# A change to a kernel

A Trainium2 kernel in raw Bass. Each change is traced through the code before it is run; then its result is given, and at the end why.

## The inputs

From the reference program:

~~~python
kernel_name = 'mk_xattn_ffn_d2_seqx_r4_d37f6e'
~~~

The reference program's inputs, by name, type and shape:

~~~text
x: float32 [8, 512, 256]
ctx_1024: float32 [8, 512, 256]
L0_xattn_ig_kernel: float32 [768, 4]
L0_xattn_ig_bias: float32 [4]
L0_xattn_fg_kernel: float32 [768, 4]
L0_xattn_fg_bias: float32 [4]
L0_xattn_outnorm_weight: float32 [4, 64]
L0_ffn_w1: float32 [256, 1024]
L0_ffn_b1: float32 [1024]
L0_ffn_w2: float32 [1024, 256]
L0_ffn_b2: float32 [256]
L1_xattn_W_Query: float32 [256, 1024]
L1_xattn_W_Key: float32 [256, 1024]
L1_xattn_W_Value: float32 [256, 1024]
L1_xattn_W_Output: float32 [1024, 256]
L1_xattn_B_Query: float32 [1024]
L1_xattn_B_Key: float32 [1024]
L1_xattn_B_Value: float32 [1024]
L1_xattn_B_Output: float32 [256]
L1_ffn_gate_w: float32 [8, 256]
L1_ffn_w1: float32 [8, 256, 256]
L1_ffn_w2: float32 [8, 256, 256]
~~~

## The kernel

This version passes the check below. Parts that the changes do not touch are left out, as marked.

~~~python
from contextlib import ExitStack
import concourse.bass as bass
from concourse import mybir
F32 = mybir.dt.float32
BF16 = mybir.dt.bfloat16
I32 = mybir.dt.int32
U32 = mybir.dt.uint32
ALU = mybir.AluOpType
ACT = mybir.ActivationFunctionType
AX = mybir.AxisListType
ds = bass.ds
P = 128
B, S, D = 8, 512, 256
N = B * S
TPB = S // P
NT = N // P
DC = D // P
MH, MD = 4, 64
F = 1024
FC = F // P
AH, AD = 16, 64
HP = AH // 2
E, EF = 8, 256
CAP = N // E
CT = CAP // P
ROW = D + E
SPARE = P
# ... lines 28 to 30 left out
def sems(ctx, nc, phase, names):
    return {n: ctx.enter_context(nc.semaphore(f"{phase}_{n}")) for n in names.split()}
def wait_apart(eng, sem, value):
    eng.wait_ge(sem, value)
    eng.nop(nofuse=True)
def norm_batch_dve(dve, s, i, x_all, tmp, wait_free):
    for t in range(TPB):
        ins = dve.bn_stats(tmp["stats"][:, t, :], x_all[:, ds(i * TPB + t, 1), :].rearrange("p a d -> p (a d)"))
    ins.then_inc(s["stats"], 1)
    wait_apart(dve, s["stats"], i + 1)
    for t in range(TPB):
        ins = dve.bn_aggr(tmp["mv"][:, t, :], tmp["stats"][:, t, :])
    ins.then_inc(s["mv"], 1)
    dve.wait_ge(s["mv"], i + 1)
    dve.tensor_scalar(tmp["ve"][:, :], tmp["mv"][:, :, 1], LN_EPS, None, ALU.add).then_inc(s["ve"], 1)
    wait_free()
    dve.wait_ge(s["rstd"], i + 1)
    for t in range(TPB):
        ins = dve.tensor_scalar(tmp["xn"][:, t, :], x_all[:, ds(i * TPB + t, 1), :].rearrange("p a d -> p (a d)"),
                                tmp["mv"][:, t, 0:1], tmp["rstd"][:, t:t + 1], ALU.subtract, ALU.mult)
    ins.then_inc(s["xn"], 1)
def norm_batch_pool(pool, s, i, tmp, minus_half):
    wait_apart(pool, s["ve"], i + 1)
    pool.tensor_tensor(tmp["rstd"][:, :], tmp["ve"][:, :], minus_half[:, 0:TPB], ALU.pow).then_inc(s["rstd"], 1)
def norm_tmp(sb, count):
    return [{"stats": sb(f"stats{n}", [P, TPB, 6], F32), "mv": sb(f"mv{n}", [P, TPB, 2], F32),
             "ve": sb(f"ve{n}", [P, TPB], F32), "rstd": sb(f"rstd{n}", [P, TPB], F32),
             "xn": sb(f"xn{n}", [P, TPB, D], F32)} for n in range(count)]
def allocator(ctx, nc, phase):
# ... lines 60 to 75 stand in the diff
                pool.memset(c["sel"][:, :, :], 0.0)
                pool.memset(c["lower"][:, :], 1.0)
                pool.memset(c["ones_row"][:, :], 1.0)
                pool.memset(c["ones_bf"][:, :], 1.0)
                pool.memset(c["minus_half"][:, :], -0.5)
                pool.memset(c["earlier"][:, :, :], 1.0).then_inc(s["zero"], 1)
                pool.wait_ge(s["zero"], 1)
# ... lines 83 to 88 left out
                pool.affine_select(out=c["earlier"][:, :, :], in_=c["earlier"][:, :, :], compare_op=ALU.is_gt,
                                   fill=0.0, base=0, pattern=[[1, E], [-1, E]], channel_multiplier=0)
                pool.iota(c["slot"][:, :], pattern=[[1, P]], base=0, channel_multiplier=0,
                          allow_small_or_imprecise_dtypes=True)
                pool.iota(c["part"][:, :], pattern=[[0, 1]], base=0, channel_multiplier=1,
                          allow_small_or_imprecise_dtypes=True)
# ... lines 95 to 101 stand in the diff
    with ExitStack() as ctx:
        sb = allocator(ctx, nc, "mg")
        tmp = norm_tmp(sb, 2)
        ctx_s = sb("ctx", [P, 2, TPB, D], F32)
        gk_in = sb("gk_in", [P, 3 * DC, 2 * MH], F32)
        gate_w = sb("gate_w", [P, 2 * DC, GW], F32)
        gbias = sb("gbias", [GW, 1], F32)
        own = sb("own", [GW, B, S], F32)
        ig, fg, absf, efg, lfg, cums, g, gmax, logmax, floor = (
            sb(n, [R, S], F32) for n in "ig fg absf efg lfg cums g gmax logmax floor".split())
        ps = ctx.enter_context(nc.psum_tensor("mg_ps", [P, 8, 512], F32))
        XN_BANK, CTX_BANK, GATE_BANK, COL_BANK = 0, 2, 4, 6
        s = sems(ctx, nc, "mg", "w bias wset gw ctx0 ctx1 stats mv ve rstd xn xn_turned ctx_turned xnT ctxT gates own own_stored "
                 "ig_in fg_in rows act_rows cols_ps cols max_stored")
        cv = ctx_in.rearrange("b (t p) d -> b p t d", p=P)
        ident = c["ident"]
        BANKS_FREE = 2
        with nc.Block() as block:
            @block.sync
            def _(sp):
# ... lines 122 to 124 left out
                def store_gates(i):
                    sp.wait_ge(s["own"], BANKS_FREE + i + 1)
# ... lines 127 to 152 left out
            def _(pool):
                pool.memset(gbias[:, :], 0.0).then_inc(s["wset"], 1)
                with pool.Fori(0, B // 2) as pair:
                    for par in range(2):
                        norm_batch_pool(pool, s, pair * 2 + par, tmp[par], c["minus_half"])
# ... lines 158 to 201 left out
            def _(act):
                def keep_turned(i):
                    act.wait_ge(s["xn_turned"], i + 1)
                    for k in range(DC):
                        ins = act.copy(xnT_all[:, k, ds(i * S, S)], ps[:, XN_BANK + k, :])
                    ins.then_inc(s["xnT"], 1)
                    act.wait_ge(s["ctx_turned"], i + 1)
                    for k in range(DC):
                        ins = act.copy(ctxT_all[:, k, ds(i * S, S)], ps[:, CTX_BANK + k, :])
                    ins.then_inc(s["ctxT"], 1)
# ... lines 212 to 224 left out
                act.wait_ge(s["rows"], 1)
# ... lines 226 to 228 left out
                act.wait_ge(s["rows"], 6)
                act.activation(floor[:, :], logmax[:, :], ACT.Exp, scale=-1.0).then_inc(s["act_rows"], 1)
            @block.vector
            def _(dve):
                dve.sem_inc(s["own"], BANKS_FREE)
                dve.memset(gate_w[:, :, :], 0.0).then_inc(s["gw"], 1)
                dve.wait_ge(s["gw"], 1)
                dve.wait_ge(s["w"], 16 * 2)
                for half in range(2):
                    src = gk_in[:, :, MH * half:MH * half + MH]
                    dst = gate_w[:, :, 32 * half:32 * half + MH]
# ... lines 240 to 246 stand in the diff
                        i = pair * 2 + par
                        norm_batch_dve(dve, s, i, x_all, tmp[par], lambda: dve.wait_ge(s["xn_turned"], i - 1))
                def row(ins, k):
                    ins.then_inc(s["rows"], 1)
                    dve.wait_ge(s["rows"], k)
# ... lines 252 to 258 left out
                row(dve.tensor_tensor_scan(cums[:, :], c["ones_row"][0:R, :], fg[:, :], 0.0, ALU.mult, ALU.add), 3)
# ... lines 260 to 263 left out
                dve.tensor_copy(cols[:, :, :, :], ps[:, COL_BANK, 0:2 * TPB * R].rearrange(
                    "p (a t r) -> p a t r", a=2, t=TPB)).then_inc(s["cols"], 1)
def mlstm_mix(nc, c, x_all, xnT_all, ctxT_all, cols, max_rows, ctx_in, outnorm):
    OFF = [0, 512, 896, 1152]
    LEN = [S - P * t for t in range(TPB)]
    PACK = sum(LEN)
    U = MH * B
    with ExitStack() as ctx:
        sb = allocator(ctx, nc, "mm")
# ... lines 273 to 284 left out
        ps = ctx.enter_context(nc.psum_tensor("mm_ps", [P, 8, 512], F32))
        M_BANK, C_BANK, H_BANK, TURN_BANK = 0, 2, 5, 7
# ... lines 287 to 309 left out
        with nc.Block() as block:
# ... lines 311 to 403 left out
                    pool.tensor_tensor(nrm[:, 7, :], nrm[:, 6, :], c["minus_half"][:, 0:MH * TPB],
                                       ALU.pow).then_inc(s["fin_pow"], 1)
# ... lines 406 to 425 left out
            def _(dve):
                def weigh(u, i, par, h):
                    dve.wait_ge(s["d_masked"], TPB * (u + 1))
                    wait_count(dve, s["pv"], u - 1)
                    for bank in range(3):
                        dve.wait_ge(s["c_ps"], u * 3 + bank + 1)
                        lo, n = OFF[bank], (LEN[bank] if bank < 2 else LEN[2] + LEN[3])
# ... lines 433 to 464 left out
                def slot(i, par, h):
                    for k, stage in ((-2, keep_head), (0, weigh)):
                        at = unit_at(i, par, h, k)
                        if at:
                            stage(*at)
# ... lines 470 to 523 stand in the diff
        tmp_in, tmp_out = norm_tmp(sb, 2)
        w1_s = sb("w1", [P, DC, F], F32)
        w2_s = sb("w2", [P, FC, D], F32)
# ... lines 527 to 529 left out
        ps = ctx.enter_context(nc.psum_tensor("mlp_ps", [P, 8, 512], F32))
        H_BANK, Y_BANK, TURN_BANK = 0, 4, 6
        YB = TPB // 2
        s = sems(ctx, nc, "mlp", "w h_ps hT y_ps y b")
        s_in = sems(ctx, nc, "mli", "stats mv ve rstd xn turned out")
        s_out = sems(ctx, nc, "mlo", "stats mv ve rstd xn turned out")
        FREE_AT_START = [s["y"], s["y_ps"], s_in["turned"], s_out["turned"], s_out["out"]]
        def every_row(eng, step):
            step(0, first=True)
            with eng.Fori(1, B - 1) as i:
                step(i)
            step(B - 1, last=True)
        with nc.Block() as block:
            @block.sync
            def _(sp):
                sp.dma_start(w1_s[:, :, :], w1.rearrange("(c p) f -> p c f", p=P)).then_inc(s["w"], 16)
                sp.dma_start(w2_s[:, :, :], w2.rearrange("(c p) d -> p c d", p=P)).then_inc(s["w"], 16)
                sp.dma_start(b1_s[:, :], b1.rearrange("(c p) -> p c", p=P), allow_slow_non_contiguous=True).then_inc(s["w"], 16)
                sp.dma_start(b2_s[:, :], b2.rearrange("(a d) -> a d", a=1).broadcast_to([P, D])).then_inc(s["w"], 16)
            @block.gpsimd
            def _(pool):
                def step(i, first=False, last=False):
                    if not last:
                        norm_batch_pool(pool, s_in, i + 1, tmp_in, c["minus_half"])
                    norm_batch_pool(pool, s_out, i, tmp_out, c["minus_half"])
                norm_batch_pool(pool, s_in, 0, tmp_in, c["minus_half"])
                every_row(pool, step)
            @block.tensor
            def _(pe):
                def turn(sn, i, tmp):
                    pe.wait_ge(sn["xn"], i + 1)
                    for k in range(DC):
                        for t in range(TPB):
                            ins = pe.transpose(ps[:, TURN_BANK + k, P * t:P * t + P], tmp["xn"][:, t, P * k:P * k + P],
                                               c["ident"][:, :])
                    ins.then_inc(sn["turned"], 1)
                def step(i, first=False, last=False):
# ... lines 567 to 596 left out
                def keep_turned(sn, i):
                    act.wait_ge(sn["turned"], i + 2)
                    for k in range(DC):
                        ins = act.copy(xnT_all[:, k, ds(i * S, S)], ps[:, TURN_BANK + k, :])
                    ins.then_inc(sn["out"], 1)
                def step(i, first=False, last=False):
                    act.wait_ge(s["y_ps"], YB * i + 1)
                    for f in range(FC):
                        act.wait_ge(s["h_ps"], FC * i + f + 1)
                        act.activation(hT[:, f, :], ps[:, H_BANK + f % 4, :], ACT.Gelu, bias=b1_s[:, f:f + 1]
                                       ).then_inc(s["hT"], 1)
                    if not last:
                        keep_turned(s_in, i + 1)
                    if not first:
                        keep_turned(s_out, i - 1)
# ... lines 612 to 638 left out
def attention(nc, c, x_all, xnT_all, ctxT_all, Wq, Wk, Wv, Wo, Bq, Bk, Bv, Bo):
# ... lines 640 to 642 left out
    with ExitStack() as ctx:
        sb = allocator(ctx, nc, "at")
# ... lines 645 to 661 left out
        ps = ctx.enter_context(nc.psum_tensor("at_ps", [P, 8, 512], F32))
        S_BANK, T_BANK, A_BANK, O_BANK, Y_BANK = 0, 2, 4, 6, 7
# ... lines 664 to 672 left out
        def every_unit(eng, body, begin_pair=None):
# ... lines 674 to 691 left out
        with nc.Block() as block:
# ... lines 693 to 751 left out
                def turn(u, j, first=False):
                    pe.wait_ge(s["pn"], NBL * u + j + 1)
                    if j >= 2:
                        wait_turned_copies(pe, u, j - 1)
                    elif not first:
                        wait_turned_copies(pe, u - 1, NBL - 1 + j)
                    for t in range(TPB):
                        ins = pe.transpose(ps[:, T_BANK + j % 2, P * t:P * t + P], Pr[:, j % 4, P * t:P * t + P],
                                           c["ident"][:, :])
                    ins.then_inc(s["t_ps"], 1)
# ... lines 762 to 848 left out
            def _(pool):
                def body(u, par, first=False, last=False, switch=None, drain=False):
                    if drain:
                        return
                    for j in range(NBL):
                        wait_apart(pool, s["rinv"], NBL * u + j + 1)
                        pool.tensor_scalar(Pr[:, j % 4, :], Pr[:, j % 4, :], rinv[:, j % 4:j % 4 + 1], 1.0,
                                           ALU.mult, ALU.mult).then_inc(s["pn"], 1)
                every_unit(pool, body)
            @block.vector
            def _(dve):
# ... lines 860 to 889 left out
                def add_out(u, half):
                    dve.wait_ge(s["y_ps"], 2 * u + half + 1)
                    xv = x_all[:, ds((u % B) * TPB + 2 * half, 2), :].rearrange("p t d -> p (t d)")
# ... lines 893 to 931 left out
                every_unit(dve, body)
                dve.wait_ge(s["x"], 2 * U)
# ... lines 934 to 960 stand in the diff
        pos = sb("pos", [P, NT, E], F32)
        need = sb("need", [P, E], F32)
# ... lines 963 to 966 left out
        rhs = sb("rhs", [P, 2, NT, 3, CT], BF16)
        got = sb("got", [P, 3, CT], F32)
# ... lines 969 to 975 stand in the diff
        def over_e(a):
            return a.rearrange("p (t a) -> p t a", a=1).broadcast_to([P, NT, E])
# ... lines 978 to 1025 stand in the diff
                                        stop=t == NT - 1)
# ... lines 1027 to 1048 stand in the diff
                v(dve.tensor_reduce(red[:, 1, :], lg[:, :, :], AX.X, ALU.add))
                v(dve.reciprocal(red[:, 2, :], red[:, 1, :]))
# ... lines 1051 to 1084 stand in the diff
                    v(dve.tensor_copy(tot[:, :, :], ps[:, 3, 0:NE].rearrange("p (t e) -> p e t", e=E)))
                    for e in range(E):
                        ins = dve.tensor_tensor_scan(offs[:, e, 1:NT + 1], c["ones_row"][:, 0:NT], tot[:, e, :], 0.0,
                                                     ALU.mult, ALU.add)
                    v(ins)
# ... lines 1090 to 1096 stand in the diff
                v(dve.tensor_tensor(t1[:, :, :], t1[:, :, :], pos[:, :, :], ALU.mult))
                v(dve.tensor_tensor(t1[:, :, :], t1[:, :, :], t2[:, :, :], ALU.add))
                v(dve.tensor_tensor(final[:, :, :], t1[:, :, :], sel[:, :, :], ALU.mult))
                dve.tensor_copy(flat(mask_b), flat(final)).then_inc(s["built"], 1)
# ... lines 1101 to 1110 left out
                v(dve.tensor_scalar(c["spare"][:, :], c["part"][:, :], float(N), None, ALU.add))
                def build(e):
# ... lines 1113 to 1119 left out
                                        c["tile_no"][:, :].rearrange("p (t a) -> p t a", a=1).broadcast_to([P, NT, CT]),
                                        ALU.mult))
                    v(dve.tensor_scalar(rhs[:, e % 2, :, 1, :], is_chunk[:, :, :], c["part"][:, 0:1], None, ALU.mult))
                    dve.tensor_copy(rhs[:, e % 2, :, 2, :], is_chunk[:, :, :]).then_inc(s["built"], 1)
                def read(e):
                    dve.wait_ge(s["slot_ps"], e + 1)
# ... lines 1126 to 1131 left out
                    v(dve.scalar_tensor_tensor(out=idx_put[:, e, :], in0=away[:, :], scalar=c["spare"][:, 0:1],
                                               in1=tok[:, :], op0=ALU.mult, op1=ALU.add))
                for e in range(E + 1):
                    if e < E:
# ... lines 1136 to 1142 stand in the diff
        w1_in = sb("w1_in", [P, 2, EC, D], F32)
        w2_in = sb("w2_in", [P, 2, DC, EF], F32)
# ... lines 1145 to 1149 left out
        xT = sb("xT", [P, 2, DC, CAP], F32)
        hT = sb("hT", [P, EC, CAP], F32)
        y = sb("y", [P, 2, CT, D], F32)
        ps = ctx.enter_context(nc.psum_tensor("ex_ps", [P, 8, 512], F32))
        W_BANK, X_BANK, H_BANK, Y_BANK = 0, 2, 4, 6
        s = sems(ctx, nc, "ex", "w0 w1 ix ix_put got0 got1 w_ps wT x_ps xT sc h_ps hT y_ps y put landed")
# ... lines 1156 to 1161 left out
        def is_first(e):
            return isinstance(e, int) and e == 0
        def is_last(e):
            return isinstance(e, int) and e == E - 1
        with nc.Block() as block:
# ... lines 1167 to 1181 left out
            def _(pool):
# ... lines 1183 to 1194 left out
                def step(e, par):
# ... lines 1196 to 1199 left out
                    pool.sem_inc(s["landed"], 1)
# ... lines 1201 to 1204 left out
                    for t in range(CT):
                        pool.indirect_dma_start(
# ... lines 1207 to 1212 stand in the diff
            def _(pe):
                def turn_weights(e, par):
# ... lines 1215 to 1227 left out
                def turn_tokens(e, par):
                    pe.wait_ge(s[f"got{par}"], 16 * CT * (e // 2 + 1))
                    if not is_first(e):
                        pe.wait_ge(s["xT"], e)
# ... lines 1232 to 1236 left out
                def step(e, par):
# ... lines 1238 to 1261 left out
            def _(act):
                def keep_tokens(e, par):
                    act.wait_ge(s["x_ps"], e + 1)
                    for k in range(DC):
                        ins = act.copy(xT[:, par, k, :], ps[:, X_BANK + k, :])
                    ins.then_inc(s["xT"], 1)
                def step(e, par):
                    if not is_first(e):
                        act.wait_ge(s["y_ps"], e)
                    for f in range(EC):
                        act.wait_ge(s["h_ps"], EC * e + f + 1)
                        act.activation(hT[:, f, :], ps[:, H_BANK + f, :], ACT.Gelu).then_inc(s["hT"], 1)
                    if not is_last(e):
                        keep_tokens(e + 1, 1 - par)
                keep_tokens(0, 0)
                every_expert(act, step)
            @block.vector
            def _(dve):
# ... lines 1280 to 1286 left out
                def step(e, par):
# ... lines 1288 to 1299 left out
                    for t in range(CT):
                        ins = dve.tensor_scalar(y[:, par, t, :],
                                                ps[:, Y_BANK + t // 2, D * (t % 2):D * (t % 2) + D],
                                                sc[:, t:t + 1], None, ALU.mult)
# ... lines 1304 to 1325 stand in the diff
        s = sems(ctx, nc, "fi", "y0 y1 sum out")
        yv = ysum[0:N, :].rearrange("(t p) d -> p t d", p=P)
        ov = out.rearrange("b (t p) d -> p (b t) d", p=P)
        with nc.Block() as block:
            @block.sync
            def _(sp):
                for i in range(B):
                    if i >= 2:
                        sp.wait_ge(s["sum"], i - 1)
                    sp.dma_start(y[:, i % 2, :, :], yv[:, i * TPB:(i + 1) * TPB, :]).then_inc(s[f"y{i % 2}"], 16)
            @block.vector
            def _(dve):
                for i in range(B):
                    dve.wait_ge(s[f"y{i % 2}"], 16 * (i // 2 + 1))
                    xv = x_all[:, i * TPB:(i + 1) * TPB, :]
                    dve.tensor_tensor(xv, xv, y[:, i % 2, :, :], ALU.add).then_inc(s["sum"], 1)
            @block.scalar
            def _(act):
                for i in range(B):
                    act.wait_ge(s["sum"], i + 1)
                    act.dma_start(ov[:, i * TPB:(i + 1) * TPB, :], x_all[:, i * TPB:(i + 1) * TPB, :]).then_inc(s["out"], 16)
                act.wait_ge(s["out"], 16 * B)
def build(nc, a, rows, ysum, gate_rows, max_rows, out):
    with ExitStack() as ctx:
        sb = allocator(ctx, nc, "k")
        x_all = sb("x", [P, NT, D], F32)
        c = {"ident": sb("ident", [P, P], F32), "sel": sb("sel", [MH, MH, P], F32), "lower": sb("lower", [P, P], F32),
# ... lines 1353 to 1371 stand in the diff
                          a["L0_xattn_outnorm_weight"])
            mlp(nc, c, x_all, xnT_all, a["L0_ffn_w1"], a["L0_ffn_b1"], a["L0_ffn_w2"], a["L0_ffn_b2"])
# ... lines 1374 to 1390 stand in the diff
        "L1_xattn_W_Key", "L1_xattn_W_Value", "L1_xattn_W_Output", "L1_xattn_B_Query", "L1_xattn_B_Key",
        "L1_xattn_B_Value", "L1_xattn_B_Output", "L1_ffn_gate_w", "L1_ffn_w1", "L1_ffn_w2"]
def kernel(**inputs):
# ... lines 1394 to 1402 left out
    rows = nc.dram_tensor("rows", (N, ROW), F32, kind="Internal").ap()
    ysum = nc.dram_tensor("ysum", (N + SPARE, D), F32, kind="Internal").ap()
    out = nc.dram_tensor("out_0", (B, S, D), F32, kind="ExternalOutput").ap()
    gate_rows = nc.dram_tensor("gate_rows", (2, B, MH, S), F32, kind="Internal").ap()
    max_rows = nc.dram_tensor("max_rows", (B, MH, S), F32, kind="Internal").ap()
# ... lines 1408 to 1410 left out
~~~

## The check

Each version is built for the chip and then run in the instruction-level simulator with its race detector on. The run must end, and the outputs must be finite and agree with the reference within bounds. A version can fail by a data race, a semaphore race, a deadlock, NaN or inf, wrong values, a read of memory that it has not written, or a refusal by the build. The simulator fills memory that was never written with NaN and refuses most reads of bytes that still belong to an earlier tile.

## Change 1, to the kernel above

~~~diff
--- before.py
+++ after.py
@@ -60,16 +60,33 @@
     def sb(name, shape, dt):
         return ctx.enter_context(nc.sbuf_tensor(f"{phase}_{name}", shape, dt))
     return sb
-def setup(nc, c, x, x_all):
+def setup(nc, c, long, x, x_all, ysum):
     with ExitStack() as ctx:
-        s = sems(ctx, nc, "st", "x zero fill")
+        s = sems(ctx, nc, "st", "zeros zero fill lower")
         with nc.Block() as block:
             @block.sync
             def _(sp):
                 xv = x.rearrange("b (t p) d -> p (b t) d", p=P)
-                for i in range(B):
-                    sp.dma_start(x_all[:, i * TPB:(i + 1) * TPB, :], xv[:, i * TPB:(i + 1) * TPB, :]).then_inc(s["x"], 16)
-                sp.wait_ge(s["x"], 16 * B)
+                sp.dma_start(x_all[:, 0:TPB, :], xv[:, 0:TPB, :]).then_inc(long["x_first"], 16)
+            @block.scalar
+            def _(act):
+                xv = x.rearrange("b (t p) d -> p (b t) d", p=P)
+                for i in range(1, B):
+                    act.dma_start(x_all[:, i * TPB:(i + 1) * TPB, :], xv[:, i * TPB:(i + 1) * TPB, :]
+                                  ).then_inc(long["x_rest"], 16)
+                act.wait_ge(s["zeros"], 1)
+                for part in range((N + SPARE) // P // E + 1):
+                    rows_left = min(E * P, N + SPARE - part * E * P)
+                    act.dma_start(ysum[part * E * P:part * E * P + rows_left, :].rearrange("(t p) d -> p t d", p=P),
+                                  c["zeros"][:, 0:rows_left // P, :]).then_inc(long["cleared"], 16)
+            @block.vector
+            def _(dve):
+                dve.memset(c["zeros"][:, :, :], 0.0).then_inc(s["zeros"], 1)
+                dve.memset(c["group"][:, :], 0.0)
+                for g in range(P // NT):
+                    dve.memset(c["group"][NT * g:NT * g + NT, NT * g:NT * g + NT], 1.0)
+                dve.wait_ge(s["fill"], 1)
+                dve.tensor_copy(c["lower_bf"][:, :], c["lower"][:, :]).then_inc(s["lower"], 1)
             @block.gpsimd
             def _(pool):
                 pool.memset(c["ident"][:, :], 0.0)
@@ -95,7 +112,7 @@
                 pool.iota(c["tile_no"][:, :], pattern=[[1, NT]], base=0, channel_multiplier=0,
                           allow_small_or_imprecise_dtypes=True).then_inc(s["fill"], 1)
                 pool.wait_ge(s["fill"], 1)
-def mlstm_gates(nc, c, x_all, xnT_all, ctxT_all, cols, gate_rows, max_rows, ctx_in, ig_kernel, ig_bias, fg_kernel,
+def mlstm_gates(nc, c, long, x_all, xnT_all, ctxT_all, cols, gate_rows, max_rows, ctx_in, ig_kernel, ig_bias, fg_kernel,
                 fg_bias):
     R = MH * B
     GW = 36
@@ -240,7 +257,9 @@
                     dve.tensor_copy(dst[:, 0:DC, :], src[:, 0:DC, :]).then_inc(s["gw"], 1)
                     dve.tensor_tensor(dst[:, DC:2 * DC, :], src[:, DC:2 * DC, :], src[:, 2 * DC:3 * DC, :],
                                       ALU.add).then_inc(s["gw"], 1)
+                dve.wait_ge(long["x_first"], 16)
                 norm_batch_dve(dve, s, 0, x_all, tmp[0], lambda: None)
+                dve.wait_ge(long["x_rest"], 16 * (B - 1))
                 norm_batch_dve(dve, s, 1, x_all, tmp[1], lambda: None)
                 with dve.Fori(1, B // 2) as pair:
                     for par in range(2):
@@ -470,54 +489,6 @@
                     if h and not (isinstance(i, int) and i == 0):
                         finish_heads(i - 1, 1 - par, h - 1)
                 every_slot(dve, slot)
-def norm_and_turn(nc, c, phase, x_all, xnT_all, rows=None):
-    with ExitStack() as ctx:
-        sb = allocator(ctx, nc, phase)
-        tmp = norm_tmp(sb, 1)[0]
-        ps = ctx.enter_context(nc.psum_tensor(f"{phase}_ps", [P, DC, 512], F32))
-        s = sems(ctx, nc, phase, "stats mv ve rstd xn turned out stored")
-        FREE_AT_START = "turned stored out".split()
-        with nc.Block() as block:
-            @block.gpsimd
-            def _(pool):
-                with pool.Fori(0, B) as i:
-                    norm_batch_pool(pool, s, i, tmp, c["minus_half"])
-            @block.vector
-            def _(dve):
-                for name in FREE_AT_START:
-                    dve.sem_inc(s[name], 1)
-                with dve.Fori(0, B) as i:
-                    def wait_free():
-                        dve.wait_ge(s["turned"], i + 1)
-                        if rows is not None:
-                            dve.wait_ge(s["stored"], 16 * i + 1)
-                    norm_batch_dve(dve, s, i, x_all, tmp, wait_free)
-            @block.tensor
-            def _(pe):
-                with pe.Fori(0, B) as i:
-                    pe.wait_ge(s["xn"], i + 1)
-                    pe.wait_ge(s["out"], i + 1)
-                    for k in range(DC):
-                        for t in range(TPB):
-                            ins = pe.transpose(ps[:, k, P * t:P * t + P], tmp["xn"][:, t, P * k:P * k + P],
-                                               c["ident"][:, :])
-                    ins.then_inc(s["turned"], 1)
-            @block.scalar
-            def _(act):
-                with act.Fori(0, B) as i:
-                    act.wait_ge(s["turned"], i + 2)
-                    for k in range(DC):
-                        ins = act.copy(xnT_all[:, k, ds(i * S, S)], ps[:, k, :])
-                    ins.then_inc(s["out"], 1)
-            if rows is not None:
-                @block.sync
-                def _(sp):
-                    rv = rows.rearrange("(b t p) d -> b p t d", p=P, t=TPB)
-                    with sp.Fori(0, B) as i:
-                        sp.wait_ge(s["xn"], i + 1)
-                        sp.dma_start(rv[ds(i, 1), :, :, 0:D].rearrange("a p t d -> p (a t) d"),
-                                     tmp["xn"][:, :, :]).then_inc(s["stored"], 16)
-                    sp.wait_ge(s["stored"], 16 * B + 1)
 def mlp(nc, c, x_all, xnT_all, w1, b1, w2, b2):
     with ExitStack() as ctx:
         sb = allocator(ctx, nc, "mlp")
@@ -934,27 +905,134 @@
                 with dve.Fori(0, NT) as t:
                     xv = x_all[:, ds(t, 1), :].rearrange("p a d -> p (a d)")
                     dve.tensor_tensor(xv, xv, bo_s[:, :], ALU.add).then_inc(s["bo_add"], 1)
-def router(nc, c, xnT_all, gate_w, rows, prob, final, idx_get, idx_put, valid):
+def logits(nc, c, x_all, gate_w, rows, lg):
+    with ExitStack() as ctx:
+        sb = allocator(ctx, nc, "lo")
+        tmp = norm_tmp(sb, 2)
+        gw = sb("gw", [E, D], F32)
+        gT = sb("gT", [P, DC, E], F32)
+        xT = sb("xT", [P, 2, DC, S], F32)
+        ps = ctx.enter_context(nc.psum_tensor("lo_ps", [P, 8, 512], F32))
+        TURN_BANK, L_BANK, G_BANK = 0, 4, 6
+        s = sems(ctx, nc, "lo", "gw gT_ps gT stats mv ve rstd xn turned xT l_ps lg stored0 stored1")
+        def every_row(step):
+            def looped(eng):
+                step(0, 0)
+                with eng.Fori(0, B // 2 - 1) as pair:
+                    step(pair * 2 + 1, 1)
+                    step(pair * 2 + 2, 0)
+                step(B - 1, 1)
+            return looped
+        def is_first(i):
+            return isinstance(i, int) and i == 0
+        with nc.Block() as block:
+            @block.sync
+            def _(sp):
+                rv = rows.rearrange("(b t p) d -> b p t d", p=P, t=TPB)
+                def step(i, par):
+                    sp.wait_ge(s["xn"], i + 1)
+                    sp.dma_start(rv[ds(i, 1), :, :, 0:D].rearrange("a p t d -> p (a t) d"),
+                                 tmp[par]["xn"][:, :, :]).then_inc(s[f"stored{par}"], 16)
+                sp.dma_start(gw[:, :], gate_w).then_inc(s["gw"], 16)
+                every_row(step)(sp)
+                sp.wait_ge(s["stored0"], 16 * B // 2)
+                sp.wait_ge(s["stored1"], 16 * B // 2)
+            @block.gpsimd
+            def _(pool):
+                every_row(lambda i, par: norm_batch_pool(pool, s, i, tmp[par], c["minus_half"]))(pool)
+            @block.vector
+            def _(dve):
+                def step(i, par):
+                    def wait_free():
+                        if not is_first(i) and not (isinstance(i, int) and i == 1):
+                            dve.wait_ge(s["turned"], i - 1)
+                            dve.wait_ge(s[f"stored{par}"], 16 * (i // 2))
+                    norm_batch_dve(dve, s, i, x_all, tmp[par], wait_free)
+                dve.wait_ge(s["gT_ps"], 1)
+                dve.tensor_copy(gT[:, :, :], ps[:, G_BANK, 0:DC * E].rearrange("p (k e) -> p k e", k=DC)
+                                ).then_inc(s["gT"], 1)
+                step(0, 0)
+                step(1, 1)
+                with dve.Fori(1, B // 2) as pair:
+                    step(pair * 2, 0)
+                    step(pair * 2 + 1, 1)
+            @block.tensor
+            def _(pe):
+                def turn(i, par):
+                    pe.wait_ge(s["xn"], i + 1)
+                    for k in range(DC):
+                        for t in range(TPB):
+                            ins = pe.transpose(ps[:, TURN_BANK + DC * par + k, P * t:P * t + P],
+                                               tmp[par]["xn"][:, t, P * k:P * k + P], c["ident"][:, :])
+                    ins.then_inc(s["turned"], 1)
+                def map_gates(i, par):
+                    pe.wait_ge(s["xT"], i + 1)
+                    if not (isinstance(i, int) and i < 2):
+                        pe.wait_ge(s["lg"], i - 1)
+                    for t in range(TPB):
+                        for k in range(DC):
+                            ins = pe.matmul(ps[:, L_BANK + par, E * t:E * t + E], xT[:, par, k, P * t:P * t + P],
+                                            gT[:, k, :], start=k == 0, stop=k == DC - 1)
+                    ins.then_inc(s["l_ps"], 1)
+                pe.wait_ge(s["gw"], 16)
+                for k in range(DC):
+                    ins = pe.transpose(ps[:, G_BANK, E * k:E * k + E], gw[:, P * k:P * k + P], c["ident"][0:E, 0:E])
+                ins.then_inc(s["gT_ps"], 1)
+                pe.wait_ge(s["gT"], 1)
+                turn(0, 0)
+                turn(1, 1)
+                map_gates(0, 0)
+                turn(2, 0)
+                map_gates(1, 1)
+                with pe.Fori(1, B // 2 - 1) as pair:
+                    turn(pair * 2 + 1, 1)
+                    map_gates(pair * 2, 0)
+                    turn(pair * 2 + 2, 0)
+                    map_gates(pair * 2 + 1, 1)
+                turn(B - 1, 1)
+                map_gates(B - 2, 0)
+                map_gates(B - 1, 1)
+            @block.scalar
+            def _(act):
+                def keep_turned(i, par):
+                    act.wait_ge(s["turned"], i + 1)
+                    for k in range(DC):
+                        ins = act.copy(xT[:, par, k, :], ps[:, TURN_BANK + DC * par + k, :])
+                    ins.then_inc(s["xT"], 1)
+                def keep_logits(i, par):
+                    act.wait_ge(s["l_ps"], i + 1)
+                    act.copy(lg[:, ds(i * TPB, TPB), :],
+                             ps[:, L_BANK + par, 0:TPB * E].rearrange("p (t e) -> p t e", e=E)).then_inc(s["lg"], 1)
+                keep_turned(0, 0)
+                with act.Fori(0, B // 2 - 1) as pair:
+                    keep_turned(pair * 2 + 1, 1)
+                    keep_logits(pair * 2, 0)
+                    keep_turned(pair * 2 + 2, 0)
+                    keep_logits(pair * 2 + 1, 1)
+                keep_turned(B - 1, 1)
+                keep_logits(B - 2, 0)
+                keep_logits(B - 1, 1)
+def router(nc, c, lg, rows, prob, final, idx_get, idx_put, valid):
     with ExitStack() as ctx:
         sb = allocator(ctx, nc, "ro")
-        gw = sb("gw", [E, D], F32)
-        gT = sb("gT", [P, DC, E], F32)
-        lT = sb("lT", [E, S], F32)
-        lg = sb("lg", [P, NT, E], F32)
         red = sb("red", [P, 3, NT], F32)
         pair_a = sb("pair_a", [P, NT, E, E], F32)
-        pair_b = sb("pair_b", [P, NT, E, E], F32)
         before = sb("before", [P, NT, E], F32)
         rank = sb("rank", [P, NT, E], F32)
         sel = sb("sel", [P, NT, E], F32)
-        key = sb("key", [P, NT, E], F32)
+        key_e = sb("key", [P, E, NT], F32)
+        key_rows = sb("key_rows", [P, 2, P], F32)
+        below = sb("below", [P, P], F32)
+        T2 = sb("T2", [P, 2], F32)
+        cand = sb("cand", [P, 2], F32)
+        step = sb("step", [P, 2], F32)
+        cnt2 = sb("cnt2", [P, 2], F32)
+        T_diag = sb("T_diag", [P, E], F32)
         t1 = sb("t1", [P, NT, E], F32)
         t2 = sb("t2", [P, NT, E], F32)
         cnt = sb("cnt", [P, E], F32)
         cnt_b = sb("cnt_b", [P, E], BF16)
         T = sb("T", [P, E], F32)
-        cand = sb("cand", [P, E], F32)
-        step = sb("step", [P, E], F32)
         mask_b = sb("mask_b", [P, NT, E], BF16)
         tot = sb("tot", [P, E, NT], F32)
         offs = sb("offs", [P, E, NT + 1], F32)
@@ -969,7 +1047,9 @@
         tok = sb("tok", [P, CT], F32)
         away = sb("away", [P, CT], F32)
         ps = ctx.enter_context(nc.psum_tensor("ro_ps", [P, 4, 512], F32))
-        s = sems(ctx, nc, "ro", "gw gT_ps gT l_ps lT lt_ps lg v ones_mm pre_mm prob exp slot_ps built")
+        s = sems(ctx, nc, "ro", "stored v key key_ps count found T_ps ones_mm pre_mm prob exp slot_ps built")
+        key = key_e[:, :, :].rearrange("p e t -> p t e")
+        HALF = E // 2
         NE = NT * E
         def flat(a):
             return a[:, :, :].rearrange("p t e -> p (t e)")
@@ -978,48 +1058,41 @@
         def over_t(a):
             return a.rearrange("p (a e) -> p a e", a=1).broadcast_to([P, NT, E])
         STEPS = list(range(2, -25, -1))
-        FREE_AT_START = "lT lg".split()
         with nc.Block() as block:
             @block.sync
             def _(sp):
-                sp.dma_start(gw[:, :], gate_w).then_inc(s["gw"], 16)
                 sp.wait_ge(s["prob"], 1)
                 with nc.allow_non_contiguous_dma("8 probabilities per row"):
-                    sp.dma_start(rows.rearrange("(t p) d -> p t d", p=P)[:, :, D:ROW], prob[:, :, :]).then_inc(s["gw"], 16)
-                sp.wait_ge(s["gw"], 32)
+                    sp.dma_start(rows.rearrange("(t p) d -> p t d", p=P)[:, :, D:ROW], prob[:, :, :]).then_inc(s["stored"], 16)
+                sp.wait_ge(s["stored"], 16)
             @block.scalar
             def _(act):
                 act.wait_ge(s["v"], 2)
                 act.activation(flat(lg), flat(lg), ACT.Exp).then_inc(s["exp"], 1)
             @block.tensor
             def _(pe):
-                pe.wait_ge(s["gw"], 16)
-                for k in range(DC):
-                    ins = pe.transpose(ps[:, 0, E * k:E * k + E], gw[:, P * k:P * k + P], c["ident"][0:E, 0:E])
-                ins.then_inc(s["gT_ps"], 1)
-                pe.wait_ge(s["gT"], 1)
-                with pe.Fori(0, B) as i:
-                    pe.wait_ge(s["lT"], i + 1)
-                    for k in range(DC):
-                        ins = pe.matmul(ps[0:E, 1, :], gT[:, k, :], xnT_all[:, k, ds(i * S, S)], start=k == 0,
-                                        stop=k == DC - 1)
-                    ins.then_inc(s["l_ps"], 1)
-                    pe.wait_ge(s["lT"], i + 2)
-                    wait_apart(pe, s["lg"], i + 1)
-                    for t in range(TPB):
-                        ins = pe.transpose(ps[:, 2, t * E:t * E + E], lT[:, P * t:P * t + P],
-                                           c["ident"][0:E, 0:E])
-                    ins.then_inc(s["lt_ps"], 1)
-                for n in range(len(STEPS) + 1):
-                    pe.wait_ge(s["built"], n + 1)
-                    pe.matmul(ps[:, 0, 0:E], c["ones_bf"][:, :], cnt_b[:, :], start=True, stop=True).then_inc(s["ones_mm"], 1)
+                pe.wait_ge(s["key"], 1)
+                for half in range(2):
+                    ins = pe.transpose(ps[:, 2, P * half:P * half + P],
+                                       key_e[:, HALF * half:HALF * half + HALF, :].rearrange("p e t -> p (e t)"),
+                                       c["ident"][:, :])
+                ins.then_inc(s["key_ps"], 1)
+                for n in range(len(STEPS)):
+                    pe.wait_ge(s["count"], n + 1)
+                    pe.matmul(ps[:, 0, 0:2], c["group"][:, :], cnt2[:, :], start=True, stop=True
+                              ).then_inc(s["found"], 1)
+                pe.wait_ge(s["count"], len(STEPS) + 1)
+                pe.matmul(ps[:, 2, 0:E], c["ones_row"][:, 0:P], T_diag[:, :], start=True, stop=True
+                          ).then_inc(s["T_ps"], 1)
+                pe.wait_ge(s["built"], 1)
+                pe.matmul(ps[:, 0, 0:E], c["ones_bf"][:, :], cnt_b[:, :], start=True, stop=True).then_inc(s["ones_mm"], 1)
                 for n in range(2):
-                    pe.wait_ge(s["built"], len(STEPS) + 2 + n)
+                    pe.wait_ge(s["built"], 2 + n)
                     pe.matmul(ps[:, 1, 0:NE], c["lower_bf"][:, :], flat(mask_b), start=True, stop=True)
                     pe.matmul(ps[:, 3, 0:NE], c["ones_bf"][:, :], flat(mask_b), start=True, stop=True
                               ).then_inc(s["pre_mm"], 1)
                 for e in range(E):
-                    pe.wait_ge(s["built"], len(STEPS) + 4 + e)
+                    pe.wait_ge(s["built"], 4 + e)
                     for t in range(NT):
                         ins = pe.matmul(ps[:, e % 2, 0:3 * CT], onehot[:, e % 2, t, :],
                                         rhs[:, e % 2, t, :, :].rearrange("p a c -> p (a c)"), start=t == 0,
@@ -1027,22 +1100,11 @@
                     ins.then_inc(s["slot_ps"], 1)
             @block.vector
             def _(dve):
-                for name in FREE_AT_START:
-                    dve.sem_inc(s[name], 1)
                 n = [0]
                 def v(ins):
                     n[0] += 1
                     ins.then_inc(s["v"], 1)
                     dve.wait_ge(s["v"], n[0])
-                dve.wait_ge(s["gT_ps"], 1)
-                dve.tensor_copy(gT[:, :, :], ps[:, 0, 0:DC * E].rearrange("p (k e) -> p k e", k=DC)).then_inc(s["gT"], 1)
-                with dve.Fori(0, B) as i:
-                    dve.wait_ge(s["l_ps"], i + 1)
-                    dve.tensor_copy(lT[:, :], ps[0:E, 1, :]).then_inc(s["lT"], 1)
-                    dve.wait_ge(s["lt_ps"], i + 1)
-                    dve.tensor_copy(lg[:, ds(i * TPB, TPB), :],
-                                    ps[:, 2, 0:TPB * E].rearrange("p (t e) -> p t e", e=E)).then_inc(s["lg"], 1)
-                dve.wait_ge(s["lg"], B + 1)
                 v(dve.tensor_reduce(red[:, 0, :], lg[:, :, :], AX.X, ALU.max))
                 v(dve.tensor_tensor(lg[:, :, :], lg[:, :, :], over_e(red[:, 0, :]), ALU.subtract))
                 dve.wait_ge(s["exp"], 1)
@@ -1051,34 +1113,49 @@
                 dve.tensor_tensor(prob[:, :, :], lg[:, :, :], over_e(red[:, 2, :]), ALU.mult).then_inc(s["prob"], 1)
                 dve.wait_ge(s["prob"], 1)
                 pj = prob[:, :, :].rearrange("p t (a e) -> p t a e", a=1).broadcast_to([P, NT, E, E])
-                pe_ = prob[:, :, :].rearrange("p t (e a) -> p t e a", a=1).broadcast_to([P, NT, E, E])
-                tie = c["earlier"][:, :, :].rearrange("p (a e) j -> p a e j", a=1).broadcast_to([P, NT, E, E])
-                v(dve.tensor_tensor(pair_a[:, :, :, :], pj, pe_, ALU.is_equal))
-                v(dve.tensor_tensor(pair_a[:, :, :, :], pair_a[:, :, :, :], tie, ALU.mult))
-                v(dve.tensor_tensor(pair_b[:, :, :, :], pj, pe_, ALU.is_gt))
-                v(dve.tensor_tensor(pair_a[:, :, :, :], pair_a[:, :, :, :], pair_b[:, :, :, :], ALU.add))
+                for e in range(E):
+                    own = prob[:, :, e:e + 1]
+                    if e:
+                        dve.tensor_tensor(pair_a[:, :, e, 0:e], prob[:, :, 0:e], own.broadcast_to([P, NT, e]), ALU.is_ge)
+                    if e < E - 1:
+                        ins = dve.tensor_tensor(pair_a[:, :, e, e + 1:E], prob[:, :, e + 1:E],
+                                                own.broadcast_to([P, NT, E - 1 - e]), ALU.is_gt)
+                    dve.memset(pair_a[:, :, e, e:e + 1], 0.0)
+                v(dve.memset(T2[:, :], 0.0))
                 v(dve.tensor_reduce(rank[:, :, :], pair_a[:, :, :, :], AX.X, ALU.add))
                 v(dve.tensor_tensor(pair_a[:, :, :, :], pair_a[:, :, :, :], pj, ALU.mult))
                 v(dve.tensor_reduce(before[:, :, :], pair_a[:, :, :, :], AX.X, ALU.add))
                 v(dve.tensor_scalar(flat(sel), flat(before), 0.9, None, ALU.is_lt))
                 v(dve.tensor_scalar(flat(rank), flat(rank), 1.0, None, ALU.add))
-                v(dve.tensor_tensor(key[:, :, :], rank[:, :, :], prob[:, :, :], ALU.subtract))
-                v(dve.tensor_tensor(key[:, :, :], key[:, :, :], sel[:, :, :], ALU.mult))
+                v(dve.tensor_tensor(key, rank[:, :, :], prob[:, :, :], ALU.subtract))
+                v(dve.tensor_tensor(key, key, sel[:, :, :], ALU.mult))
                 v(dve.tensor_scalar(flat(t1), flat(sel), -FAR, FAR, ALU.mult, ALU.add))
-                v(dve.tensor_tensor(key[:, :, :], key[:, :, :], t1[:, :, :], ALU.add))
-                v(dve.memset(T[:, :], 0.0))
+                dve.tensor_tensor(key, key, t1[:, :, :], ALU.add).then_inc(s["key"], 1)
+                dve.wait_ge(s["key"], 1)
                 def count(which):
-                    v(dve.tensor_tensor(t2[:, :, :], key[:, :, :], over_t(which), ALU.is_lt))
+                    v(dve.tensor_tensor(t2[:, :, :], key, over_t(which), ALU.is_lt))
                     v(dve.tensor_reduce(cnt[:, :], t2[:, :, :].rearrange("p t e -> p e t"), AX.X, ALU.add))
                     dve.tensor_copy(cnt_b[:, :], cnt[:, :]).then_inc(s["built"], 1)
+                dve.wait_ge(s["key_ps"], 1)
+                v(dve.tensor_copy(key_rows[:, :, :], ps[:, 2, 0:2 * P].rearrange("p (a q) -> p a q", a=2)))
                 for k, bit in enumerate(STEPS):
-                    v(dve.tensor_scalar(cand[:, :], T[:, :], 2.0 ** bit, None, ALU.add))
-                    count(cand[:, :])
-                    dve.wait_ge(s["ones_mm"], k + 1)
-                    v(dve.tensor_scalar(step[:, :], ps[:, 0, 0:E], float(CAP), 2.0 ** bit, ALU.is_lt, ALU.mult))
-                    v(dve.tensor_tensor(T[:, :], T[:, :], step[:, :], ALU.add))
+                    v(dve.tensor_scalar(cand[:, :], T2[:, :], 2.0 ** bit, None, ALU.add))
+                    for half in range(2):
+                        ins = dve.tensor_scalar(below[:, :], key_rows[:, half, :], cand[:, half:half + 1], 0.0,
+                                                ALU.is_lt, ALU.add, accum_out=cnt2[:, half:half + 1])
+                    ins.then_inc(s["count"], 1)
+                    dve.wait_ge(s["found"], k + 1)
+                    v(dve.tensor_scalar(step[:, :], ps[:, 0, 0:2], float(CAP), 2.0 ** bit, ALU.is_lt, ALU.mult))
+                    v(dve.tensor_tensor(T2[:, :], T2[:, :], step[:, :], ALU.add))
+                one = c["ident"][:, :].rearrange("p (g r) -> p g r", r=NT)[:, :, 0]
+                for half in range(2):
+                    ins = dve.tensor_scalar(T_diag[:, HALF * half:HALF * half + HALF], one, T2[:, half:half + 1], None,
+                                            ALU.mult)
+                ins.then_inc(s["count"], 1)
+                dve.wait_ge(s["T_ps"], 1)
+                v(dve.tensor_copy(T[:, :], ps[:, 2, 0:E]))
                 count(T[:, :])
-                dve.wait_ge(s["ones_mm"], len(STEPS) + 1)
+                dve.wait_ge(s["ones_mm"], 1)
                 v(dve.tensor_scalar(need[:, :], ps[:, 0, 0:E], -1.0, float(CAP), ALU.mult, ALU.add))
                 def ranks(k):
                     dve.wait_ge(s["pre_mm"], k + 1)
@@ -1090,7 +1167,7 @@
                     v(dve.tensor_tensor(pos[:, :, :], ps[:, 1, 0:NE].rearrange("p (t e) -> p t e", e=E),
                                         offs[:, :, 0:NT].rearrange("p e t -> p t e"), ALU.add))
                 v(dve.memset(offs[:, :, :], 0.0))
-                v(dve.tensor_tensor(t1[:, :, :], key[:, :, :], over_t(T[:, :]), ALU.is_equal))
+                v(dve.tensor_tensor(t1[:, :, :], key, over_t(T[:, :]), ALU.is_equal))
                 dve.tensor_copy(flat(mask_b), flat(t1)).then_inc(s["built"], 1)
                 ranks(0)
                 v(dve.tensor_tensor(pos[:, :, :], pos[:, :, :], over_t(need[:, :]), ALU.is_lt))
@@ -1136,7 +1213,7 @@
                         build(e)
                     if e:
                         read(e - 1)
-def experts(nc, c, rows, ysum, w1, w2, idx_get, idx_put, valid):
+def experts(nc, c, long, rows, ysum, w1, w2, idx_get, idx_put, valid):
     EC = EF // P
     with ExitStack() as ctx:
         sb = allocator(ctx, nc, "ex")
@@ -1207,6 +1284,7 @@
                             out=ysum, out_offset=bass.IndirectOffsetOnAxis(ap=ix[:, par, 1, t:t + 1], axis=0),
                             in_=y[:, par, t, :], in_offset=None, compute_op=ALU.add).then_inc(s["put"], 16)
                 gather(0, 0)
+                pool.wait_ge(long["cleared"], 16 * ((N + SPARE) // P // E + 1))
                 every_expert(pool, step)
                 pool.wait_ge(s["put"], 16 * CT * E)
             @block.tensor
@@ -1304,22 +1382,6 @@
                     ins.then_inc(s["y"], 1)
                 keep_weights(0, 0)
                 every_expert(dve, step)
-def clear_sum(nc, ysum):
-    with ExitStack() as ctx:
-        z = ctx.enter_context(nc.sbuf_tensor("cl_z", [P, D], F32))
-        s = sems(ctx, nc, "cl", "z out")
-        R = (N + SPARE) // P
-        with nc.Block() as block:
-            @block.vector
-            def _(dve):
-                dve.memset(z[:, :], 0.0).then_inc(s["z"], 1)
-            @block.sync
-            def _(sp):
-                sp.wait_ge(s["z"], 1)
-                yv = ysum.rearrange("(t p) d -> t p d", p=P)
-                for t in range(R):
-                    sp.dma_start(yv[t], z[:, :]).then_inc(s["out"], 16)
-                sp.wait_ge(s["out"], 16 * R)
 def finish(nc, x_all, ysum, out):
     with ExitStack() as ctx:
         y = ctx.enter_context(nc.sbuf_tensor("fi_y", [P, 2, TPB, D], F32))
@@ -1353,19 +1415,17 @@
              "lower_bf": sb("lower_bf", [P, P], BF16), "ones_row": sb("ones_row", [P, S], F32),
              "ones_bf": sb("ones_bf", [P, P], BF16), "minus_half": sb("minus_half", [P, 16], F32),
              "earlier": sb("earlier", [P, E, E], F32), "slot": sb("slot", [P, P], F32), "part": sb("part", [P, 1], F32),
-             "tile_no": sb("tile_no", [P, NT], F32), "spare": sb("spare", [P, 1], F32)}
-        setup(nc, c, a["x"], x_all)
-        with nc.Block() as block:
-            @block.vector
-            def _(dve):
-                dve.tensor_copy(c["lower_bf"][:, :], c["lower"][:, :])
+             "tile_no": sb("tile_no", [P, NT], F32), "spare": sb("spare", [P, 1], F32), "group": sb("group", [P, P], F32),
+             "zeros": sb("zeros", [P, E, D], F32)}
+        long = sems(ctx, nc, "k", "x_first x_rest cleared")
+        setup(nc, c, long, a["x"], x_all, ysum)
         with ExitStack() as mid:
             sbm = allocator(mid, nc, "m")
             ctxT_all = sbm("ctxT", [P, DC, N], F32)
             xnT_all = sbm("xnT", [P, DC, N], F32)
             with ExitStack() as mix:
                 cols = allocator(mix, nc, "mx")("cols", [P, 2, TPB, MH * B], F32)
-                mlstm_gates(nc, c, x_all, xnT_all, ctxT_all, cols, gate_rows, max_rows, a["ctx_1024"],
+                mlstm_gates(nc, c, long, x_all, xnT_all, ctxT_all, cols, gate_rows, max_rows, a["ctx_1024"],
                             a["L0_xattn_ig_kernel"], a["L0_xattn_ig_bias"], a["L0_xattn_fg_kernel"],
                             a["L0_xattn_fg_bias"])
                 mlstm_mix(nc, c, x_all, xnT_all, ctxT_all, cols, max_rows, a["ctx_1024"],
@@ -1374,17 +1434,16 @@
             attention(nc, c, x_all, xnT_all, ctxT_all, a["L1_xattn_W_Query"], a["L1_xattn_W_Key"],
                       a["L1_xattn_W_Value"], a["L1_xattn_W_Output"], a["L1_xattn_B_Query"], a["L1_xattn_B_Key"],
                       a["L1_xattn_B_Value"], a["L1_xattn_B_Output"])
-        clear_sum(nc, ysum)
         prob = sb("prob", [P, NT, E], F32)
         final = sb("final", [P, NT, E], F32)
         idx_get = sb("idx_get", [P, E, CT], I32)
         idx_put = sb("idx_put", [P, E, CT], I32)
         valid = sb("valid", [P, E, CT], F32)
         with ExitStack() as mid:
-            xnT_all = allocator(mid, nc, "r")("xnT", [P, DC, N], F32)
-            norm_and_turn(nc, c, "n3", x_all, xnT_all, rows)
-            router(nc, c, xnT_all, a["L1_ffn_gate_w"], rows, prob, final, idx_get, idx_put, valid)
-        experts(nc, c, rows, ysum, a["L1_ffn_w1"], a["L1_ffn_w2"], idx_get, idx_put, valid)
+            lg = allocator(mid, nc, "r")("lg", [P, NT, E], F32)
+            logits(nc, c, x_all, a["L1_ffn_gate_w"], rows, lg)
+            router(nc, c, lg, rows, prob, final, idx_get, idx_put, valid)
+        experts(nc, c, long, rows, ysum, a["L1_ffn_w1"], a["L1_ffn_w2"], idx_get, idx_put, valid)
         finish(nc, x_all, ysum, out)
 _INS = ["x", "ctx_1024", "L0_xattn_ig_kernel", "L0_xattn_ig_bias", "L0_xattn_fg_kernel", "L0_xattn_fg_bias",
         "L0_xattn_outnorm_weight", "L0_ffn_w1", "L0_ffn_b1", "L0_ffn_w2", "L0_ffn_b2", "L1_xattn_W_Query",
~~~

### Trace

1. Hunks in order.
 - `setup` gains `long`, `ysum`; x loads on sp/act (`x_first`, `x_rest`), clears ysum (`cleared`), builds `zeros`, `group`, `lower_bf` on the vector engine.
 - `mlstm_gates` waits for `x_first`, `x_rest`.
 - `norm_and_turn` removed; `logits` added (PSUM banks 0-6, `tmp` x2, `xT`, `lg`).
 - `router`: key transposed to `key_rows`, search on `T2`, `cand`, `cnt2`, then `T_diag`; `built` renumbered; `pair_b` removed.
 - `experts`: pool waits for `cleared`. `clear_sum` removed.
 - `build`: `group` (512 B), `zeros` (8 KiB per partition), `long` semaphores.

2. x loads. sp posts 16 on `x_first` for tiles 0..3; act posts 7 x 16 = 112 on `x_rest`. Can a norm read unlanded tiles? Batch 0 reads tiles 0..3 after `wait_ge(long["x_first"], 16)`. Batch 1 follows `wait_ge(long["x_rest"], 16 * (B - 1))` = 112, the full total, so no partial completions of several transfers can satisfy it early. Loop batches 2..7 follow on the same engine, and later phases follow that phase's block. The semaphores live in the outer stack, so they survive `setup`.

3. ysum clear. (4096+128)//128 = 33, 33//8 + 1 = 5 parts: four of 1024 rows and a last of min(1024, 4224-4096) = 128 rows with `zeros[:, 0:1, :]`. Act waits for `zeros` before reading. Five increments make 80, and the pool wait is 16 * 5 = 80. Scatter-adds start only in `every_expert(pool, step)`, after that wait; `gather(0, 0)` is before it but its visible role is reading rows. Nothing rewrites `zeros`. Closed by `pool.wait_ge(long["cleared"], ...)`.

4. `lower_bf`. Formerly copied in its own block; now after `dve.wait_ge(s["fill"], 1)`. The increment sits on the pool's last iota. Does that cover the writes to `lower`? The Trainium skill (PSUM page) calls the GpSimd queue strict FIFO, and the GPSIMD page warns only that cores run ahead of one another; an instruction's completion needs all eight cores, and each core works through its share in order, so the last completion implies the earlier ones. The lines shaping `lower` are left out, but all lie before the iota.

5. `group`. `memset(group, 0.0)` is followed by four memsets to partitions and columns 32g..32g+31, starts 0, 32, 64, 96, legal starts. Can the zero land after the one? There is no semaphore between them, while `gate_w` has one for a similar overwrite. Both are writes on one engine in FIFO order through one pipeline, with no read of the result; the hazard measured by the Trainium skill's VectorE page is a read after a write. A write-order reversal has no mechanism there, though a detector could be stricter. Possible, not shown. The first PE reader is phases later.

6. `logits`, vector side. Batches alternate `tmp[par]`. For i = 2: `turned` >= 1, `stored0` >= 16, meaning row 0 turned and stored. For i = 3: `turned` >= 2, `stored1` >= 16. For i = 7: `turned` >= 6, `stored1` >= 48, rows 1, 3, 5. Row i's store is issued after xn(i), which follows that wait, so each stored semaphore has one transfer in flight. Final waits of 64 match four stores each. `rstd[par]` is rewritten only after `ve`, which follows the stats wait and thereby the older xn reads.

7. `logits`, PE against act. PE order: turn0, turn1, map0, turn2, map1, then (turn3, map2, turn4, map3), (turn5, map4, turn6, map5), turn7, map6, map7. turn2 overwrites banks 0-1 after map0 waited `xT` >= 1. turn3 overwrites banks 2-3 after map1 waited `xT` >= 2. turn7 follows map5, which waited `xT` >= 6. Act writes `xT[par]` for row 2 after `turned` >= 3; turn2 comes after map0 on PE, whose matmuls complete in order, so map0 has read the buffer. map2 waits `lg` >= 1 before bank 4 is reused.
 Act order: turned0, then turned1, logits0, turned2, logits1 and so on; each needs only an earlier PE item, so no cycle arises. All eight rows appear on every engine.

8. Gate accumulation. For each t, k = 0 starts and k = 1 stops before the next t. The next start clears the bank's written bits but not its data, and the finished columns are not accumulated onto again. Operands: `xT` [128, 128] stationary, `gT` [128, 8] moving, output [128, 8]; `gT` was copied from bank 6 after `gT_ps`. Act copies `lg` for each i; router reads it in the next block.

9. Ranking. The old mask was p_j > p_e, or equal with j earlier than e. The new code writes j < e with `is_ge`, j > e with `is_gt`, and the diagonal 0. For e = 0 only columns 1..7 and the diagonal; for e = 7 columns 0..6 and the diagonal. Every element is written once, and `v(dve.memset(T2...))` completes last, before the reduce. `exp` still follows `v` >= 2: reduce and subtract are the first two.

10. Search. `key_e` half h transposed gives partition 32*g + t, column q, expert 4h + g. `key_rows` is copied after `key_ps`. `cnt2[:, h]` counts keys below `cand[:, h]`. `group` sums the 32 tiles of each expert on every partition of the group. Then `step` tests against CAP, matching the old loop. Trip k = 0: `count` 1, `found` 1; k = 26: `count` 27, `found` 27. Bank 0 is rewritten only after the next `count`, which follows the `v` on `step`.

11. `below` is written twice with no wait between. It is never read; same-engine FIFO writes as in step 5. The accumulator outputs go to different columns, and the increment sits on the second.

12. T back to columns. `one[p, g]` = ident[p, 32g], so `T_diag[32g, 4h+g]` = `T2[32g, h]` and other rows are 0. A ones matmul gives T for expert 4h+g on every partition. `count` reaches 28 = `len(STEPS) + 1`. Equality of key and T needs this fp32 product by 1 with zero addends to keep T; a 1.0 weight and zero sums leave the value unchanged in fp32 arithmetic. Bank 2 was emptied to `key_rows` long before.

13. `built`: count(T) gives 1, equality mask 2, final mask 3, build(e) 4+e; PE waits 1, 2+n, 4+e. The removed `ones_mm` trips leave one increment and a wait of 1. The `rows` store of `prob` touches columns D:ROW and waits 16 on its own semaphore.

14. Space. `group` and `zeros` add about 8.5 KiB in every phase; the attention and mix totals cannot be formed since allocations are left out. Visible phases sit well under the limit.

15. Weighing. No certain fault was found. Residual risks are the unwaited overwrites of `group` and `below`, fp32 exactness of T, and the unseen space total. The riskiest new access is the ysum scatter against its early clear, closed by the `cleared` wait of 80. The forecast is a pass.

Verdict before the run: it passes the check (chance of passing: 75 in 100).

### Result

The version failed with a data race.

~~~text
RaceCondition: Single-core race (core 0)
WRITE(k_group) without proper synchronization with prior op WRITE(k_group) which is DVE instruction #2, but this WRITE is only synchronized with DVE instructions through #0.
Prior Instruction I-71 : DVE Memset out=[dt.float32@k_group_set:[[128, 128], [1, 128]]] mode=Const constant=0 
Current Instruction I-72 : DVE Memset out=[dt.float32@k_group_set:[[128, 32], [1, 32]]] mode=Const constant=1065353216 
~~~

## Trying a fix

Step 5 found it: I-71 is the zero `memset` of `k_group`, DVE #2; I-72 writes its first [128, 32] block of ones, synchronized only through #0. The zero needs a completion wait. Step 11's twice-written `below` repeats the slip; separate halves cure that.

~~~diff
--- before.py
+++ after.py
@@ -63,5 +63,5 @@
 def setup(nc, c, long, x, x_all, ysum):
     with ExitStack() as ctx:
-        s = sems(ctx, nc, "st", "zeros zero fill lower")
+        s = sems(ctx, nc, "st", "zeros zero fill lower group")
         with nc.Block() as block:
             @block.sync
@@ -83,5 +83,6 @@
             def _(dve):
                 dve.memset(c["zeros"][:, :, :], 0.0).then_inc(s["zeros"], 1)
-                dve.memset(c["group"][:, :], 0.0)
+                dve.memset(c["group"][:, :], 0.0).then_inc(s["group"], 1)
+                dve.wait_ge(s["group"], 1)
                 for g in range(P // NT):
                     dve.memset(c["group"][NT * g:NT * g + NT, NT * g:NT * g + NT], 1.0)
@@ -1023,5 +1024,5 @@
         key_e = sb("key", [P, E, NT], F32)
         key_rows = sb("key_rows", [P, 2, P], F32)
-        below = sb("below", [P, P], F32)
+        below = sb("below", [P, 2, P], F32)
         T2 = sb("T2", [P, 2], F32)
         cand = sb("cand", [P, 2], F32)
@@ -1142,5 +1143,5 @@
                     v(dve.tensor_scalar(cand[:, :], T2[:, :], 2.0 ** bit, None, ALU.add))
                     for half in range(2):
-                        ins = dve.tensor_scalar(below[:, :], key_rows[:, half, :], cand[:, half:half + 1], 0.0,
+                        ins = dve.tensor_scalar(below[:, half, :], key_rows[:, half, :], cand[:, half:half + 1], 0.0,
                                                 ALU.is_lt, ALU.add, accum_out=cnt2[:, half:half + 1])
                     ins.then_inc(s["count"], 1)
~~~

The wait for `group` >= 1 orders the zero before all four disjoint blocks of ones. The halves of `below` no longer overlap, and the next trip follows `found` and two `v` waits. The cost is one semaphore and 512 bytes per partition in the router. No count of another semaphore moves. The remaining risk is a second fault in the new `logits` or search code, which the early stop left unrun; the recounted waits there make a pass likelier. Chance of passing: 77 in 100.

The patched version passed the check.

The run accepts the wait on `group` and the halves of `below` together. The message names only `group`; that `below` would have been refused too is inferred from the same pattern. The run tested neither hunk alone, and the patched version was not run on a chip. The patch cures the fault and gives up no part of the change. One reading needs correction. "first [128, 32] block of ones": `[128, 32]` is a step and a count, and the block is 32 by 32.

## Why change 1 failed

The deciding rule behind the message: overlapping writes on the vector engine need a semaphore wait or an explicit drain between them that covers the first write's completion, and program order does not count. Before the change neither `group` nor this `below` existed, and the old search put each vector write behind a `v` or another wait.

Whether a chip would be harmed is unclear. The Trainium skill's VectorE page measures stale reads after writes without a semaphore and says that an instruction that is not held starts earlier. Here both accesses are writes, and no run printed here tries that on a chip.

The trace in hindsight. Step 5 found the exact pair and dismissed it: "A write-order reversal has no mechanism there, though a detector could be stricter." It took FIFO order through one pipeline as enough for overlapping writes, and left the stricter detector at "Possible, not shown." Step 11 closed `below` the same way, by "same-engine FIFO writes".

The printed code gave the contrary evidence. For `gate_w`, the zero memset increments `gw` and the engine runs `dve.wait_ge(s["gw"], 1)` before overwriting parts of it. In `setup`, the pool increments `zero` and waits for it after its fills. Step 5 even cited the first and did not weigh it. The check also names a race detector.

Step 15 then called both overwrites residual risks and still forecast a pass. It also named the `ysum` scatter the riskiest new access, although a wait closed that one and the two overwrites had none. The patched version has neither pair unordered: `group` gets a wait, and `below` gets separate halves within a trip, with `count` and `found` between trips. The counts in steps 2, 3, 6, 7, 10 and 13 hold on recount.

To carry over. In raw Bass, when a change adds a fill followed by overwrites of parts of it, or a scratch buffer written twice in a row on the vector engine, look for a semaphore wait or an explicit drain between each overlapping pair that covers the first write's completion; under this race detector the vector engine's program order does not replace it, even when nothing reads the first result in between.
